# A change to a kernel

A Trainium2 kernel in raw Bass. Each change is traced through the code before it is run; then its result is given, and at the end why.

## The kernel

This version passes the check below. Parts that the changes do not touch are left out, as marked.

~~~python
from contextlib import ExitStack
import math
import concourse.bass as bass
from concourse import mybir
F32 = mybir.dt.float32
F32R = mybir.dt.float32r
I32 = mybir.dt.int32
U32 = mybir.dt.uint32
ALU = mybir.AluOpType
ACT = mybir.ActivationFunctionType
AX_X = mybir.AxisListType.X
P = 128
BANK = 512
# ... lines 14 to 17 left out
def resid_stack_kernel(nc, x, lengths, languages, labels, codebook, log_dt, C_ri, log_A_real, A_imag, D_skip,
                       W1, Wr, A_lang, B_lang, W2, A_lab, B_lab, W3, scale_log, A3_lora, B3_lora, out):
    B, H, L = x.shape
    N = A_imag.shape[1]
    NC = L // P
    E, R, _ = A_lang.shape
    ER = E * R
    NL, _, RL = A_lab.shape
    LR = NL * RL
    R3 = A3_lora.shape[0]
    K_CODES = codebook.shape[0]
    HB = 2
    TILES = H // HB
    SPAN = 32
    LOWC = ER + E + LR
    C_H, C_LOG, C_LOW = L, L + ER, L + ER + E
    MW = L + LOWC
    EW = L + ER
    KP = 2 * P
    PARTS = P // SPAN
    MULT = SPAN + 2 * PARTS + 2
    assert (B, N, ER, LR, HB * B, L // SPAN) == (64, 64, 128, 160, P, SPAN)
    MT = EW // P
    kpad = nc.dram_tensor("kpad", [H, 2, KP], F32, kind="Internal").ap()
    cursor = [(nc.sbuf_base + 31) // 32 * 32]
    def place(name, shape, dt, at=None):
        off = cursor[0] if at is None else at
        size = 4 * math.prod(shape[1:])
        t = nc.alloc_sbuf_tensor_at(name, shape, dt, offset=off)
        cursor[0] = off + (size + 31) // 32 * 32
        return t
    QUARTERS = 4
    QO = L // QUARTERS
    QT_TILES = QO // P
    QCOLS = QT_TILES * L
    ident = place("ident", [P, P], F32)
    iota = place("iota", [P, K_CODES], F32)
# ... lines 55 to 65 left out
    region_carry = cursor[0]
    QT = place("QT", [P, NC, EW], F32)
# ... lines 68 to 73 left out
    cursor[0] = after_lowrank
    Bw3 = place("Bw3", [P, NC, 3 * RL], F32)
    A3 = [place("A3a", [P, NC, QO], F32)]
    region_q = cursor[0]
# ... lines 78 to 92 left out
    E1 = place("E1", [P, NC, EW], F32, at=region_m)
    A2 = place("A2", [P, NC, L], F32)
    LA = place("LA", [P, NC, NL, RL], F32)
    W2s = place("W2s", [P, 2, L], F32)
    B3s = place("B3s", [2 * R3, L], F32R)
    A3hh = place("A3hh", [2 * R3, L], F32R)
    A3lo = place("A3lo", [2 * R3, L], F32R)
    assert cursor[0] <= region_carry, (cursor[0], region_carry)
    A3.append(place("A3b", [P, NC, QO], F32, at=region_lowrank))
    m32 = place("m32", [P, 2, QO], F32)
# ... lines 103 to 110 stand in the diff
    turns = place("turns", [P, H, MULT], F32)
    rem = place("rem", [P, H, MULT], F32)
# ... lines 113 to 119 left out
    Kl = place("Kl", [H, P], F32R)
    assert cursor[0] <= region_q + 4 * (5 * QCOLS + 2 * 1024)
# ... lines 122 to 137 stand in the diff
    len_f = place("len_f", [P, B], F32)
    ids_i = place("ids_i", [P, 2], I32)
    ids_f = place("ids_f", [P, 2], F32)
    lidx = place("lidx", [P, NC, B], F32)
    zpad = place("zpad", [H, 2, P], F32)
    cbw = place("cbw", [P, 4, K_CODES], F32)
# ... lines 144 to 149 stand in the diff
    at_quant2, at_quant3 = (region_q + 4 * (n * QCOLS + 2 * 1024) for n in (5, 6))
    X = place("X", [P, HB, HB * NC, SPAN], F32, at=at_quant2)
    XT = place("XT", [P, HB, HB * NC, SPAN], F32)
    assert cursor[0] <= at_quant3
    QB = place("QB", [P, HB, PARTS, SPAN], F32, at=at_quant3)
# ... lines 155 to 170 left out
    SL_ROWS = NC // HB
# ... lines 172 to 182 left out
    with ExitStack() as ctx:
        bank = [ctx.enter_context(nc.psum_tensor(f"bank{n}", [P, BANK], F32)) for n in range(8)]
        def sem(name):
            return ctx.enter_context(nc.semaphore(name))
        ld_kgen, ld_codes, ld_ids, ld_d = sem("ld_kgen"), sem("ld_codes"), sem("ld_ids"), sem("ld_d")
        ld_b3, ld_a3, ld_rank, ld_blang, ld_la = sem("ld_b3"), sem("ld_a3"), sem("ld_rank"), sem("ld_blang"), sem("ld_la")
        ld_w1, ld_scale = [sem(f"ld_w1_block{it}") for it in range(NC)], sem("ld_scale")
# ... lines 190 to 197 stand in the diff
        tab_rem, tab_sin, tab_pow, tab_out = sem("tab_rem"), sem("tab_sin"), sem("tab_pow"), sem("tab_out")
# ... lines 199 to 205 stand in the diff
        passed = {e: sem(f"waits_passed_{e}") for e in ("dve", "pool")}
        def hold(eng, name):
# ... lines 208 to 227 stand in the diff
        M_LAST = mno["m", LAST_Q, 0]
        KERN_IN = 6
# ... lines 230 to 233 left out
        def stage(j):
            return bank[jobno[j] % 2]
        def m_parts(q, mt):
            cols = slice(q * QO, (q + 1) * QO)
# ... lines 238 to 272 left out
        with nc.Block() as block:
            @block.sync
            def _(sp):
# ... lines 276 to 285 left out
                def load_within(i):
                    sp.wait_ge(t0_done, HB * i)
                    load_toep(i)
                def load_w2(ot):
                    sp.dma_start(W2s[:, ot % 2, :], W2[ot * P:(ot + 1) * P, :]).then_inc(ld_w2[ot % 2], 16)
# ... lines 291 to 319 stand in the diff
                for it in range(NC):
                    sp.dma_start(LA[:, it, :, :], A_lab[:, it * P:(it + 1) * P, :].rearrange("l i r -> i l r")).then_inc(ld_la, 16)
                def next_w3(q):
# ... lines 323 to 331 stand in the diff
                    next_w3(q)
                sp.wait_ge(stage_full, jobno["a3", 2, 3] + 1)
# ... lines 334 to 359 left out
            def _(pool):
# ... lines 361 to 386 left out
                def c_lo(i):
                    pool.wait_ge(ch_done, i + 1)
                    pool.tensor_tensor(Cl[:, :, :].rearrange("p h (k m) -> p h k m", k=PARTS), QC[:, :, :, :],
                                       Ch[:, :, :].bitcast(F32).rearrange("p h (k m) -> p h k m", k=PARTS), ALU.subtract).then_inc(cl_done, 1)
                n_step = [0]
                def step(ins):
                    n_step[0] += 1
# ... lines 394 to 399 stand in the diff
                pool.wait_ge(a3_pad, 1)
# ... lines 401 to 411 stand in the diff
                    step(pool.tensor_tensor(out, nx[:, 6, 0:w], b, ALU.add))
                def e1_diagonal(it):
                    pool.wait_ge(ld_w1[it], 16)
                    d = E1[:, it, it * P:(it + 1) * P]
                    pool.tensor_tensor(d, d, ident[:, :], ALU.add).then_inc(e1_ready, 1)
                def a2_diagonal(it):
                    pool.wait_ge(stage_free, jobno[("w2t", it, it // 4)] + 1)
                    d = A2[:, it, it * P:(it + 1) * P]
                    pool.tensor_tensor(d, d, ident[:, :], ALU.add).then_inc(a2_ready, 1)
                t = [nx[:, n, :] for n in range(6)]
# ... lines 422 to 456 stand in the diff
                madd(rem_n, turn_n, -TWO_PI[1], rem_n)
# ... lines 458 to 472 stand in the diff
                    if j == ("lap", MT - 1):
                        pool.wait_ge(lowrank_hi, 3)
                        pool.tensor_tensor(Ml[:, :, C_H:C_LOW], AT[:, :, :], Mh[:, :, C_H:C_LOW].bitcast(F32), ALU.subtract).then_inc(lowrank_lo, 1)
                        pool.tensor_tensor(Ml[:, :, C_LOW:MW], LAp[:, 0:NC, :], Mh[:, :, C_LOW:MW].bitcast(F32), ALU.subtract).then_inc(lowrank_lo, 1)
# ... lines 477 to 483 left out
                    elif name == "m":
# ... lines 485 to 487 left out
                        rows, hi, lo = m_parts(q, mt)
                        if mt == MT:
                            rows = slice(2 * RL, 3 * RL)
# ... lines 491 to 521 left out
            def _(pe):
# ... lines 523 to 592 left out
                def tile(i, next1, next2, next3, first=False):
# ... lines 594 to 611 left out
                        state_transpose(i + 3)
# ... lines 613 to 619 stand in the diff
                    for n in range(count):
                        last = one(stage(j), n)
                    last.then_inc(stage_full, 1)
                def scale_t():
                    pe.wait_ge(ld_scale, 16)
                    several(("scale",), NC, lambda ps, g: pe.transpose(ps[:, g * NC:(g + 1) * NC], scale8[:, g::NC], ident[0:NC, 0:NC]))
# ... lines 626 to 637 stand in the diff
                    factors = ((B3s[:, o:o + P], A3hh[:, cols]), (B3s[:, o:o + P], A3lo[:, cols]))
                    several(("delta", q, n), 2, lambda ps, m: pe.matmul(ps[:, :], *factors[m], start=(m == 0), stop=(m == 1)))
                def w2t(ot, half):
# ... lines 641 to 648 left out
                def codes():
# ... lines 650 to 655 left out
                def at(g):
# ... lines 657 to 660 left out
                def wrt():
                    several(("wrt",), NC, lambda ps, c: pe.transpose(ps[:, c * E:(c + 1) * E], Wr_nat[:, c * P:(c + 1) * P], ident[0:E, 0:E]))
                def qt0(part):
                    if part == 0:
                        pe.wait_ge(a2_ready, 1)
                        pe.wait_ge(stage_free, jobno[("w2t", 0, 1)] + 1)
# ... lines 667 to 688 stand in the diff
                    several(("lap", mt), NC, lambda ps, it: pe.matmul(
# ... lines 690 to 696 left out
                def kern(part):
# ... lines 698 to 701 left out
                    for h in range(part * H // 4, (part + 1) * H // 4):
                        last = pe.matmul(bank[2][0:SPAN, PARTS * h:PARTS * (h + 1)], Vt[:, h, :], X1T[:, h, 0:PARTS], start=True, stop=True)
# ... lines 704 to 757 left out
            def _(act):
# ... lines 759 to 839 left out
                def step(ins):
                    n_step[0] += 1
                    ins.then_inc(act_step, 1)
                    act.wait_ge(act_step, n_step[0])
# ... lines 844 to 846 left out
                def sines(k):
                    act.wait_ge(tab_rem, k + 1)
                    rows = slice(k * HH, (k + 1) * HH)
# ... lines 850 to 856 left out
                def state_columns():
# ... lines 858 to 862 left out
                    for hh, rows in enumerate((lo_n, hi_n)):
                        for n, (t, scale) in enumerate(((pow_r, 1.0), (pow_i, 1.0), (pow_i, -1.0))):
                            last = act.activation(coef[rows, :, :, n], t[rows, hh:H:HB, C_CHUNK:MULT], ACT.Copy, scale=scale)
                    last.then_inc(cols_ready, 1)
                def kernel_rows():
# ... lines 868 to 875 stand in the diff
                    step(act.activation(nat[:, 4, :], nat[:, 3, :], ACT.Sin, scale=0.5))
                    step(act.activation(nat[:, 5, :], nat[:, 3, :], ACT.Abs))
                    act.activation(nat[:, 6, :], nat[:, 5, :], ACT.Sin, bias=half_pi[0:H, 0:1], scale=-0.5).then_inc(nat_sin, 1)
                def init_quarter(q):
                    act.activation(qq[q][:, :, :].rearrange("p t k -> p (t k)"), cb[:, 0:1].to_broadcast([P, QCOLS]), ACT.Copy).then_inc(quant_init, 1)
                for j in order:
                    name, *which = j
# ... lines 883 to 897 stand in the diff
                        q, n = which
# ... lines 899 to 912 stand in the diff
                        take(j, tabs[:, :, :], stage(j)[:, 0:4 * H].rearrange("p (q h) -> p q h", q=4))
                    elif name == "at":
                        g = which[0]
# ... lines 916 to 936 stand in the diff
                        if mt == MT - 1:
                            act.wait_ge(stage_free, jobno[j] + 1)
                            act.activation(Mh[:, :, C_H:C_LOW], AT[:, :, :], ACT.Copy).then_inc(lowrank_hi, 1)
                            act.activation(Mh[:, :, C_LOW:MW], LAp[:, 0:NC, :], ACT.Copy).then_inc(lowrank_hi, 1)
# ... lines 941 to 946 left out
                    else:
                        q, mt = which
                        n = mno[j]
                        rows, hi, _ = m_parts(q, mt)
# ... lines 951 to 997 left out
            def _(dve):
# ... lines 999 to 1057 left out
                    def step(ins):
                        done[0] += 1
                        ins.then_inc(gate_step, 1)
                        dve.wait_ge(gate_step, GATE_STEPS * i + done[0])
# ... lines 1062 to 1139 left out
                def step(ins):
                    n_step[0] += 1
                    ins.then_inc(dve_step, 1)
                    dve.wait_ge(dve_step, n_step[0])
                def exp_to(dst, src, rows, w):
                    t = [ex[0:rows, n, 0:w] for n in range(6)]
                    bits = ex_bits[0:rows, 0:w]
                    step(dve.tensor_scalar(t[0], src, -87.0, 88.0, ALU.max, ALU.min))
                    step(dve.tensor_scalar(t[1], t[0], 1.0 / math.log(2.0), MAGIC, ALU.mult, ALU.add))
                    step(dve.tensor_scalar(t[2], t[1], MAGIC, None, ALU.subtract))
                    step(dve.scalar_tensor_tensor(t[3], t[2], -LN2_HI, t[0], ALU.mult, ALU.add))
                    step(dve.scalar_tensor_tensor(t[4], t[2], -LN2_LO, t[3], ALU.mult, ALU.add))
                    step(dve.tensor_scalar(t[5], t[4], 1.0 / math.factorial(7), None, ALU.mult))
                    for n in range(6, 0, -1):
                        step(dve.scalar_tensor_tensor(t[5], t[5], 1.0 / math.factorial(n), t[4], ALU.add, ALU.mult))
                    step(dve.tensor_scalar(t[5], t[5], 1.0, None, ALU.add))
                    step(dve.tensor_scalar(bits, t[2], 127.0, float(1 << 23), ALU.add, ALU.mult))
                    step(dve.tensor_tensor(dst, t[5], bits.bitcast(F32), ALU.mult))
# ... lines 1158 to 1175 left out
                while s >= 1:
                    mid, below, above = (tau[:, a:a + K_CODES - 2 * s + 1:2 * s] for a in (s, 0, 2 * s))
# ... lines 1178 to 1183 stand in the diff
                s = 1
                while s < K_CODES:
                    step(dve.tensor_copy(b[:, 0:s], a[:, 0:s]))
                    step(dve.tensor_tensor(b[:, s:], a[:, s:], a[:, 0:K_CODES - s], ALU.add))
                    a, b = b, (w2 if b is w1 else w1)
                    s *= 2
# ... lines 1190 to 1204 stand in the diff
                step(dve.tensor_scalar(langbias[:, :], iota[:, 0:E], ids_f[:, 0:1], 5.0, ALU.is_equal, ALU.mult))
                dve.tensor_scalar(labsel[:, :], iota[:, 0:NL], ids_f[:, 1:2], None, ALU.is_equal).then_inc(early_done, 1)
# ... lines 1207 to 1254 stand in the diff
                step(dve.tensor_copy(held[:, 0:1], cb[:, 0:1]))
                step(dve.tensor_copy(held[:, 1:K_CODES], kept_code[:, 0:K_CODES - 1]))
# ... lines 1257 to 1263 left out
                def rise_from(k, at, vf, qf):
                    k = nc.s_assert_within(k, 0, K_CODES - 1, skip_runtime_bounds_check_because="k is below n_kept")
                    assert n_ch == 2
                    for c in range(n_ch):
                        dve.wait_ge(dve_step, at - 1 + c)
                        dve.tensor_scalar(step_t[:, c, :], vf[:, c * CH:(c + 1) * CH], kept_tau[:, bass.ds(k, 1)], rise[:, bass.ds(k, 1)],
                                          ALU.is_gt, ALU.mult).then_inc(dve_step, 1)
                    for c in range(n_ch):
# ... lines 1272 to 1277 stand in the diff
                    tiles = slice(q * QT_TILES, (q + 1) * QT_TILES)
                    vf, df, qf = (t[:, :, :].rearrange("p t k -> p (t k)") for t in (vq, dq[q % 2], qq[q]))
# ... lines 1280 to 1288 left out
                    base = n_step[0]
# ... lines 1290 to 1308 left out
                        dve.tensor_tensor(qq[q][:, t, :], qq[q][:, t, :], vq[:, t, :], ALU.add).then_inc(v_used, 1)
# ... lines 1310 to 1315 stand in the diff
                    rows = slice(half * HH, (half + 1) * HH)
# ... lines 1317 to 1325 left out
                for half in range(2):
                    rows = slice(half * HH, (half + 1) * HH)
                    sine, cosine, mag = theta[:, rows, :], turns[:, rows, :], expo[:, rows, :]
# ... lines 1329 to 1407 left out
~~~

## The check

Each version is built for the chip and then run in the instruction-level simulator with its race detector on. The run must end, and the outputs must be finite and agree with the reference within bounds. A version can fail by a data race, a semaphore race, a deadlock, NaN or inf, wrong values, a read of memory that it has not written, or a refusal by the build. The simulator fills memory that was never written with NaN and refuses most reads of bytes that still belong to an earlier tile.

## Change 1, to the kernel above

~~~diff
--- before.py
+++ after.py
@@ -103,8 +103,7 @@
     assert cursor[0] <= after_lowrank
     scale8 = place("scale8", [NC, P * NC], F32, at=region_q + 4 * (4 * QCOLS + 2 * 1024))
     B3n = place("B3n", [P, NC, R3], F32, at=region_q + 4 * (5 * QCOLS + 2 * 1024))
-    B3raw = place("B3raw", [2 * R3, L], F32, at=region_q + 4 * (6 * QCOLS + 2 * 1024))
-    A3raw = place("A3raw", [2 * R3, L], F32)
+    A3raw = place("A3raw", [2 * R3, L], F32, at=region_q + 4 * (6 * QCOLS + 2 * 1024))
     HH = H // 2
     C_U, C_W, C_CHUNK = slice(SPAN, SPAN + PARTS), slice(SPAN + PARTS, SPAN + 2 * PARTS), SPAN + 2 * PARTS
     theta = place("theta", [P, H, MULT], F32, at=region_q)
@@ -122,16 +121,7 @@
     at_turns, at_expo = region_q + 4 * H * MULT, region_q + 12 * H * MULT
     toep = place("toep", [P, HB, 2, P], F32R, at=at_turns)
     Vt = place("Vt", [P, H, SPAN], F32, at=region_q - 4 * NC * QO)
-    nat = place("nat", [H, 16, N], F32, at=region_carry + 4 * 2 * EW)
-    logs = place("logs", [H, 1 + N], F32)
-    exps = place("exps", [H, 1 + N], F32)
-    c_in = place("c_in", [H, N, 2], F32)
-    nat4 = place("nat4", [H, 4, 2 * N], F32)
-    ex = place("ex", [P, 6, H], F32)
-    ex_bits = place("ex_bits", [P, H], I32)
-    nx = place("nx", [H, 7, 1 + N], F32)
-    nx_bits = place("nx_bits", [H, 1 + N], I32)
-    A_nat = place("A_nat", [P, L], F32)
+    A_nat = place("A_nat", [P, L], F32, at=region_carry + 4 * 2 * EW)
     Wr_nat = place("Wr_nat", [E, L], F32)
     BwIn = place("BwIn", [P, NC, RL], F32)
     len_i = place("len_i", [P, B], I32)
@@ -144,6 +134,16 @@
     cbs = place("cbs", [P, 4], F32)
     codesT = place("codesT", [K_CODES, 3, P], F32)
     sel = place("sel", [K_CODES, K_CODES], F32)
+    cursor[0] = max(cursor[0], region_carry + 4 * 5 * EW)
+    nat = place("nat", [H, 16, N], F32)
+    logs = place("logs", [H, 1 + N], F32)
+    exps = place("exps", [H, 1 + N], F32)
+    c_in = place("c_in", [H, N, 2], F32)
+    nat4 = place("nat4", [H, 4, 2 * N], F32)
+    ex = place("ex", [P, 6, H], F32)
+    ex_bits = place("ex_bits", [P, H], I32)
+    nx = place("nx", [H, 7, 1 + N], F32)
+    nx_bits = place("nx_bits", [H, 1 + N], I32)
     assert cursor[0] <= region_carry + 4 * NC * EW
     CB = NC * B
     SB = CB - B
@@ -190,8 +190,8 @@
         ld_c = sem("ld_c")
         ld_w2, ld_w3 = [sem("ld_w2a"), sem("ld_w2b")], [sem(f"ld_w3_tile{t}") for t in range(QT_TILES)]
         kpad_stored = sem("kpad_stored")
-        consts_ready, pool_step, bw_ready, e1_ready, a2_ready = (
-            sem("consts_ready"), sem("pool_step"), sem("bw_ready"), sem("e1_ready"), sem("a2_ready"))
+        ident_ready, consts_ready, pool_step, bw_ready, e1_ready, a2_ready = (
+            sem("ident_ready"), sem("consts_ready"), sem("pool_step"), sem("bw_ready"), sem("e1_ready"), sem("a2_ready"))
         dve_step, act_step, stage_full, stage_free = sem("dve_step"), sem("act_step"), sem("stage_full"), sem("stage_free")
         places_ready, sel_ready, early_done = sem("places_ready"), sem("sel_ready"), sem("early_done")
         nat_rem, nat_sin, nat4_ready = sem("nat_rem"), sem("nat_sin"), sem("nat4_ready")
@@ -199,7 +199,7 @@
         exp_ready, exp_done, cols_ready, a3_pad = sem("exp_ready"), sem("exp_done"), sem("cols_ready"), sem("a3_pad")
         kern_full, kern_taken, kernT_full = sem("kern_full"), sem("kern_taken"), sem("kernT_full")
         kf_ready, kh_ready, kl_ready = sem("kf_ready"), sem("kh_ready"), sem("kl_ready")
-        b3_hi, b3_lo = sem("b3_hi"), sem("b3_lo")
+        b3t_full, b3_hi, b3_lo, qt0_full = sem("b3t_full"), sem("b3_hi"), sem("b3_lo"), sem("qt0_full")
         quant_init, quant_done, v_used = sem("quant_init"), sem("quant_done"), sem("v_used")
         qt_full, qt_free, a3_ready = sem("qt_full"), sem("qt_free"), sem("a3_ready")
         m_full, m_taken, m_lo, lowrank_hi, lowrank_lo = sem("m_full"), sem("m_taken"), sem("m_lo"), sem("lowrank_hi"), sem("lowrank_lo")
@@ -208,20 +208,21 @@
             eng.sem_inc(passed[name], 1)
         def deltas(q):
             return [("delta", q, n) for n in range(2 * QT_TILES)]
-        order = [("scale",), ("b3t", 0), ("b3t", 1), ("w2t", 0, 0), ("w2t", 0, 1), ("qt0", 0), ("codesT",)] + deltas(0)
-        order += [("qt0", 1), ("codes",)]
-        between = {1: [("nat4",), ("at", 0), ("at", 1), ("wrt",)] + deltas(1)[:2], 2: deltas(1)[2:], 5: deltas(2)[:2], 6: deltas(2)[2:]}
-        for kt in range(NC):
+        order = [("w2t", 0, 0), ("w2t", 0, 1), ("scale",), ("b3t", 0), ("b3t", 1), ("qt0", 0)] + deltas(0)
+        order += [("codesT",), ("qt0", 1), ("codes",), ("w2t", 1, 0), ("w2t", 1, 1)]
+        order += [("qt", 1, 0), ("qt", 0, 1), ("w2t", 2, 0), ("w2t", 2, 1), ("qt", 1, 1), ("at", 0), ("at", 1), ("wrt",)] + deltas(1)[:2]
+        between = {2: deltas(1)[2:], 4: [("nat4",)], 5: deltas(2)[:2], 6: deltas(2)[2:]}
+        for kt in range(2, NC):
             if kt + 1 < NC:
                 order += [("w2t", kt + 1, 0), ("w2t", kt + 1, 1)]
-            order += [("qt", kt)] + between.get(kt, [])
+            order += [("qt", kt, 0), ("qt", kt, 1)] + between.get(kt, [])
         order += deltas(3)[:2] + [("a3", 0, n) for n in range(4)] + [("lap", mt) for mt in range(MT)] + deltas(3)[2:]
         for q in range(QUARTERS):
             for mt in range(MT + 1):
                 order += [("m", q, mt)]
                 if q + 1 < QUARTERS and mt in (3, 5, 7, 8):
                     order += [("a3", q + 1, (3, 5, 7, 8).index(mt))]
-        jobs = [j for j in order if j[0] not in ("qt0", "qt", "m")]
+        jobs = [j for j in order if j[0] not in ("b3t", "qt0", "qt", "m")]
         jobno = {j: n for n, j in enumerate(jobs)}
         mno = {j: n for n, j in enumerate(j for j in order if j[0] == "m")}
         LAST_Q = QUARTERS - 1
@@ -291,29 +292,29 @@
                 def load_w3(q, t):
                     sp.dma_start(vq[:, t, :], W3[q * QO + t * P:q * QO + (t + 1) * P, :]).then_inc(ld_w3[t], 16)
                 sp.dma_start(cb[:, :], bass.AP(codebook.tensor, 0, [[0, P], [1, K_CODES]])).then_inc(ld_codes, 16)
-                sp.dma_start(logs[:, 0:1], log_dt.rearrange("(h a) -> h a", a=1)).then_inc(ld_kgen, 16)
-                sp.dma_start(logs[:, 1:1 + N], log_A_real).then_inc(ld_kgen, 16)
-                sp.dma_start(nat[:, 0, :], A_imag).then_inc(ld_kgen, 16)
-                sp.dma_start(B3n[:, :, :], B3_lora.rearrange("(p t) r -> p t r", t=NC)).then_inc(ld_b3, 16)
                 sp.dma_start(scale8[:, :], scale_log.rearrange("(t p) g a -> t (p g a)", p=P)).then_inc(ld_scale, 16)
-                for n in range(2):
-                    sp.dma_start(A3raw[n * R3:(n + 1) * R3, :], A3_lora).then_inc(ld_a3, 16)
-                load_w2(0)
-                sp.dma_start(c_in[:, :, :], C_ri).then_inc(ld_c, 16)
+                for it in range(NC):
+                    sp.dma_start(E1[:, it, 0:L], W1[it * P:(it + 1) * P, :]).then_inc(ld_w1[it], 16)
+                for t in range(QT_TILES):
+                    load_w3(0, t)
+                load_w2(1)
                 sp.dma_start(len_i[:, :], bass.AP(lengths.tensor, 0, [[0, P], [1, B]])).then_inc(ld_ids, 16)
                 for hh in range(HB):
                     rows = slice(hh * B, (hh + 1) * B)
                     sp.dma_start(ids_i[rows, 0:1], languages.rearrange("(b a) -> b a", a=1)).then_inc(ld_ids, 16)
                     sp.dma_start(ids_i[rows, 1:2], labels.rearrange("(b a) -> b a", a=1)).then_inc(ld_ids, 16)
-                load_w2(1)
+                def next_w2(ot):
+                    sp.wait_ge(stage_full, jobno[("w2t", ot - 2, 1)] + 1)
+                    load_w2(ot)
+                next_w2(2)
                 for it in range(NC):
                     sp.dma_start(E1[:, it, L:EW].rearrange("p (e r) -> p e r", e=E),
                                  B_lang[:, it * P:(it + 1) * P, :].rearrange("e o r -> o e r")).then_inc(ld_blang, 16)
-                for t in range(QT_TILES):
-                    load_w3(0, t)
+                sp.dma_start(c_in[:, :, :], C_ri).then_inc(ld_c, 16)
                 sp.dma_start(A_nat[:, :], A_lang.rearrange("e r d -> (e r) d")).then_inc(ld_rank, 16)
                 sp.dma_start(Wr_nat[:, :], Wr).then_inc(ld_rank, 16)
                 sp.dma_start(BwIn[:, :, :], B_lab.rearrange("(t p) r -> p t r", p=P)).then_inc(ld_rank, 16)
+                next_w2(3)
                 sp.wait_ge(consts_ready, 1)
                 sp.dma_start(kpad[:, :, 0:P], zpad[:, :, :]).then_inc(kpad_stored, 16)
                 sp.dma_start(Drow[:, :], D_skip.rearrange("(a h) -> a h", a=1)).then_inc(ld_d, 16)
@@ -323,9 +324,8 @@
                     for t in range(QT_TILES):
                         sp.wait_ge(v_used, QT_TILES * (q - 1) + t + 1)
                         load_w3(q, t)
-                for ot in range(2, NC):
-                    sp.wait_ge(stage_full, jobno[("w2t", ot - 2, 1)] + 1)
-                    load_w2(ot)
+                for ot in range(4, NC):
+                    next_w2(ot)
                     if ot == 5:
                         next_w3(1)
                 for q in range(2, QUARTERS):
@@ -394,6 +394,8 @@
                     ins.then_inc(pool_step, 1)
                     pool.wait_ge(pool_step, n_step[0])
                 step(pool.memset(ident[:, :], 0.0))
+                pool.affine_select(out=ident[:, :], in_=ident[:, :], compare_op=ALU.not_equal, fill=1.0, base=0,
+                                   pattern=[[-1, P]], channel_multiplier=1).then_inc(ident_ready, 1)
                 step(pool.memset(half_pi[:, :], math.pi / 2))
                 step(pool.memset(zpad[:, :, :], 0.0))
                 pool.memset(A3lo[R3:, :].bitcast(F32), 0.0).then_inc(a3_pad, 1)
@@ -401,11 +403,12 @@
                 for t, pattern, base, multiplier in ((mrow[:, 0:SPAN], [[1, SPAN]], 0, 0), (mrow[:, C_U], [[SPAN, PARTS]], 0, 0),
                                                      (mrow[:, C_W], [[-SPAN, PARTS]], P - SPAN + 1, 0),
                                                      (mrow[:, C_CHUNK:MULT], [[P, 2]], P, 0),
-                                                     (iota[:, :], [[1, K_CODES]], 0, 0), (lidx[:, :, :], [[P, NC], [0, B]], 0, 1)):
+                                                     (iota[:, :], [[1, K_CODES]], 0, 0)):
                     pool.iota(t, pattern=pattern, base=base, channel_multiplier=multiplier, allow_small_or_imprecise_dtypes=True)
-                pool.affine_select(out=ident[:, :], in_=ident[:, :], compare_op=ALU.not_equal, fill=1.0, base=0,
-                                   pattern=[[-1, P]], channel_multiplier=1).then_inc(consts_ready, 1)
+                pool.iota(lidx[:, :, :], pattern=[[P, NC], [0, B]], base=0, channel_multiplier=1,
+                          allow_small_or_imprecise_dtypes=True).then_inc(consts_ready, 1)
                 pool.wait_ge(consts_ready, 1)
+                pool.wait_ge(ident_ready, 1)
                 def madd(out, a, scale, b):
                     w = out.shape[1]
                     step(pool.tensor_scalar(nx[:, 6, 0:w], a, scale, None, ALU.mult))
@@ -422,35 +425,42 @@
                 def poly(n):
                     step(pool.tensor_scalar(t[5], t[5], 1.0 / math.factorial(n), None, ALU.add))
                     step(pool.tensor_tensor(t[5], t[5], t[4], ALU.mult))
+                e1_diagonal(0)
+                a2_diagonal(0)
+                e1_diagonal(1)
+                pool.wait_ge(e1_ready, 2)
+                pool.wait_ge(a2_ready, 1)
                 pool.wait_ge(ld_kgen, 48)
                 step(pool.tensor_scalar(t[0], logs[:, :], -87.0, 88.0, ALU.max, ALU.min))
                 step(pool.tensor_scalar(t[1], t[0], 1.0 / math.log(2.0), MAGIC, ALU.mult, ALU.add))
                 step(pool.tensor_scalar(t[2], t[1], MAGIC, None, ALU.subtract))
+                e1_diagonal(2)
+                pool.wait_ge(e1_ready, 3)
                 madd(t[3], t[2], -LN2_HI, t[0])
                 madd(t[4], t[2], -LN2_LO, t[3])
-                e1_diagonal(0)
-                pool.wait_ge(e1_ready, 1)
-                step(pool.tensor_scalar(t[5], t[4], 1.0 / math.factorial(7), None, ALU.mult))
-                for n in (6, 5, 4):
-                    poly(n)
-                e1_diagonal(1)
-                a2_diagonal(0)
-                e1_diagonal(2)
-                pool.wait_ge(e1_ready, 3)
-                pool.wait_ge(a2_ready, 1)
-                for n in (3, 2, 1):
-                    poly(n)
                 e1_diagonal(3)
                 pool.wait_ge(e1_ready, 4)
+                step(pool.tensor_scalar(t[5], t[4], 1.0 / math.factorial(7), None, ALU.mult))
+                poly(6)
+                e1_diagonal(4)
+                pool.wait_ge(e1_ready, 5)
+                poly(5)
+                poly(4)
+                e1_diagonal(5)
+                pool.wait_ge(e1_ready, 6)
+                poly(3)
+                poly(2)
+                e1_diagonal(6)
+                pool.wait_ge(e1_ready, 7)
+                poly(1)
                 step(pool.tensor_scalar(t[5], t[5], 1.0, None, ALU.add))
+                e1_diagonal(7)
+                pool.wait_ge(e1_ready, 8)
                 step(pool.tensor_scalar(nx_bits[:, :], t[2], 127.0, float(1 << 23), ALU.add, ALU.mult))
                 step(pool.tensor_tensor(exps[:, :], t[5], nx_bits[:, :].bitcast(F32), ALU.mult))
                 dt, dtA_re, dtA_im, rem_n, turn_n = exps[:, 0:1], nat[:, 1, :], nat[:, 2, :], nat[:, 3, :], nat[:, 7, :]
                 step(pool.tensor_scalar(dtA_re, exps[:, 1:1 + N], dt, -1.0, ALU.mult, ALU.mult))
                 step(pool.tensor_scalar(dtA_im, nat[:, 0, :], dt, None, ALU.mult))
-                e1_diagonal(4)
-                e1_diagonal(5)
-                pool.wait_ge(e1_ready, 6)
                 step(pool.tensor_scalar(turn_n, dtA_im, 1.0 / (2 * math.pi), MAGIC, ALU.mult, ALU.add))
                 step(pool.tensor_scalar(turn_n, turn_n, MAGIC, None, ALU.subtract))
                 madd(rem_n, turn_n, -TWO_PI[0], dtA_im)
@@ -458,15 +468,14 @@
                 step(pool.tensor_scalar(turn_n, turn_n, -TWO_PI[2], None, ALU.mult))
                 pool.tensor_tensor(rem_n, rem_n, turn_n, ALU.add).then_inc(nat_rem, 1)
                 pool.wait_ge(nat_rem, 1)
-                e1_diagonal(6)
-                e1_diagonal(7)
                 a2_diagonal(1)
                 pool.wait_ge(ld_blang, 16 * NC)
                 pool.tensor_scalar(E1[:, :, L:EW], E1[:, :, L:EW], 2.0, None, ALU.mult).then_inc(e1_ready, 1)
+                a2_diagonal(2)
                 pool.wait_ge(ld_rank, 48)
                 for n in range(3):
                     pool.tensor_scalar(Bw3[:, :, n * RL:(n + 1) * RL], BwIn[:, :, :], 0.5, None, ALU.mult).then_inc(bw_ready, 1)
-                for it in range(2, NC):
+                for it in range(3, NC):
                     a2_diagonal(it)
                 for j in order:
                     name, *which = j
@@ -613,7 +622,7 @@
                     if next2:
                         within(i + 2, 1)
                     low_out(i)
-                pe.wait_ge(consts_ready, 1)
+                pe.wait_ge(ident_ready, 1)
                 def several(j, count, one):
                     if jobno[j] >= 2:
                         pe.wait_ge(stage_free, jobno[j] - 1)
@@ -626,12 +635,13 @@
                 def b3t(g):
                     if g == 0:
                         pe.wait_ge(ld_b3, 16)
-                    several(("b3t", g), 4, lambda ps, n: pe.transpose(
-                        ps[0:R3, n * P:(n + 1) * P], B3n[:, 4 * g + n, :], ident[:, :]))
+                    for n in range(4):
+                        last = pe.transpose(bank[5 + g][0:R3, n * P:(n + 1) * P], B3n[:, 4 * g + n, :], ident[:, :])
+                    last.then_inc(b3t_full, 1)
                 def delta(q, n):
                     t, half = n // 2, n % 2
                     if q == 0 and n == 0:
-                        pe.wait_ge(b3_lo, 2)
+                        pe.wait_ge(b3_lo, 3)
                         pe.wait_ge(a3_pad, 1)
                     o = (q * QT_TILES + t) * P
                     cols = slice(half * BANK, (half + 1) * BANK)
@@ -667,22 +677,25 @@
                     for it in range(part * NC // 2, (part + 1) * NC // 2):
                         pe.wait_ge(e1_ready, it + 1)
                         for n in range(2):
-                            pe.matmul(bank[2 + n][:, :], A2[:, it, 0:P], E1[:, it, n * BANK:(n + 1) * BANK], start=(it == 0), stop=(it == NC - 1))
-                def qt(kt):
-                    pe.wait_ge(a2_ready, kt + 1)
-                    pe.wait_ge(stage_free, jobno[("w2t", kt, 1)] + 1)
-                    if kt >= 2:
-                        pe.wait_ge(qt_free, kt - 1)
+                            last = pe.matmul(bank[2 + n][:, :], A2[:, it, 0:P], E1[:, it, n * BANK:(n + 1) * BANK],
+                                             start=(it == 0), stop=(it == NC - 1))
+                    if part == 1:
+                        last.then_inc(qt0_full, 1)
+                def qt(kt, part):
+                    if part == 0:
+                        pe.wait_ge(a2_ready, kt + 1)
+                        pe.wait_ge(stage_free, jobno[("w2t", kt, 1)] + 1)
+                        if kt >= 2:
+                            pe.wait_ge(qt_free, kt - 1)
+                    elif kt == 0:
+                        pe.wait_ge(e1_ready, NC + 1)
                     s = 2 + 3 * (kt % 2)
-                    for n, (a, b) in enumerate(((0, BANK), (BANK, L), (L, EW))):
-                        if kt == 0 and a < L:
-                            continue
-                        if kt == 0:
-                            pe.wait_ge(e1_ready, NC + 1)
+                    for n, (a, b) in (((0, (0, BANK)), (1, (BANK, L))), ((2, (L, EW)),))[part]:
                         for it in range(NC):
                             last = pe.matmul(bank[s + n][:, 0:b - a], A2[:, it, kt * P:(kt + 1) * P], E1[:, it, a:b],
                                              start=(it == 0), stop=(it == NC - 1))
-                    last.then_inc(qt_full, 1)
+                    if part == 1:
+                        last.then_inc(qt_full, 1)
                 def lap(mt):
                     if mt == 0:
                         pe.wait_ge(ld_la, 16 * NC)
@@ -868,8 +881,13 @@
                     act.activation(Vt[lo_n, :, :], pow_r[lo_n, :, 0:SPAN], ACT.Copy)
                     act.activation(Vt[hi_n, :, :], pow_i[hi_n, :, 0:SPAN], ACT.Copy).then_inc(cols_ready, 1)
                 lo_n, hi_n = slice(0, N), slice(N, 2 * N)
-                for it in range(NC):
-                    act.dma_start(E1[:, it, 0:L], W1[it * P:(it + 1) * P, :]).then_inc(ld_w1[it], 16)
+                act.dma_start(W2s[:, 0, :], W2[0:P, :]).then_inc(ld_w2[0], 16)
+                act.dma_start(B3n[:, :, :], B3_lora.rearrange("(t p) r -> p t r", p=P)).then_inc(ld_b3, 16)
+                for n in range(2):
+                    act.dma_start(A3raw[n * R3:(n + 1) * R3, :], A3_lora).then_inc(ld_a3, 16)
+                act.dma_start(logs[:, 0:1], log_dt.rearrange("(h a) -> h a", a=1)).then_inc(ld_kgen, 16)
+                act.dma_start(logs[:, 1:1 + N], log_A_real).then_inc(ld_kgen, 16)
+                act.dma_start(nat[:, 0, :], A_imag).then_inc(ld_kgen, 16)
                 def nat_sine():
                     act.wait_ge(nat_rem, 1)
                     act.wait_ge(consts_ready, 1)
@@ -883,15 +901,10 @@
                     if name == "scale":
                         take(j, scale3[:, :, :].rearrange("p t g -> p g t"), stage(j)[:, 0:NC * NC].rearrange("p (g t) -> p g t", t=NC))
                     elif name == "b3t":
-                        blocks = slice(4 * which[0], 4 * which[0] + 4)
-                        act.wait_ge(stage_full, jobno[j] + 1)
-                        for rows in (slice(0, R3), slice(R3, 2 * R3)):
-                            last = act.activation(B3raw[rows, :].rearrange("r (p t) -> r t p", t=NC)[:, blocks, :],
-                                                  stage(j)[0:R3, :].rearrange("r (t p) -> r t p", t=4), ACT.Copy, scale=0.5)
-                        last.then_inc(stage_free, 1)
-                        if which[0] == 1:
-                            act.wait_ge(stage_free, jobno[j] + 1)
-                            act.activation(B3s[:, :], B3raw[:, :], ACT.Copy).then_inc(b3_hi, 1)
+                        g = which[0]
+                        act.wait_ge(b3t_full, g + 1)
+                        act.activation(B3s[0:R3, g * BANK:(g + 1) * BANK], bank[5 + g][0:R3, :], ACT.Copy, scale=0.5).then_inc(b3_hi, 1)
+                        if g == 1:
                             act.wait_ge(ld_a3, 32)
                             act.activation(A3hh[:, :], A3raw[:, :], ACT.Copy).then_inc(b3_hi, 1)
                     elif name == "delta":
@@ -899,14 +912,12 @@
                         if n == 0 and q >= 2:
                             act.wait_ge(quant_done, q - 1)
                         take(j, dq[q % 2][:, n // 2, n % 2 * BANK:(n % 2 + 1) * BANK], stage(j)[:, :])
-                        if (q, n) == (0, 2 * QT_TILES - 1):
-                            nat_sine()
-                            init_quarter(0)
                     elif name == "w2t":
                         ot, half = which
                         take(j, A2[:, 4 * half:4 * half + 4, ot * P:(ot + 1) * P], stage(j)[:, :].rearrange("p (t k) -> p t k", t=4))
                     elif name == "codesT":
                         take(j, codesT[:, :, :], stage(j)[0:K_CODES, 0:3 * P].rearrange("p (n k) -> p n k", n=3))
+                        init_quarter(0)
                     elif name == "codes":
                         take(j, steps[:, :, :], stage(j)[:, 0:2 * K_CODES].rearrange("p (n k) -> p n k", n=2))
                     elif name == "nat4":
@@ -916,21 +927,29 @@
                         take(j, AT[:, 4 * g:4 * g + 4, 0:ER], stage(j)[:, :].rearrange("p (c e) -> p c e", c=4))
                     elif name == "wrt":
                         take(j, AT[:, :, ER:ER + E], stage(j)[:, 0:NC * E].rearrange("p (c e) -> p c e", c=NC))
+                    elif name == "qt0":
+                        if which[0] == 1:
+                            act.wait_ge(qt0_full, 1)
+                            act.activation(QT[:, 0, 0:BANK], bank[2][:, :], ACT.Copy)
+                            act.activation(QT[:, 0, BANK:L], bank[3][:, :], ACT.Copy)
                     elif name == "qt":
-                        kt = which[0]
+                        kt, part = which
+                        if part == 0:
+                            continue
                         if kt == 2:
                             act.wait_ge(bw_ready, 3)
                             act.wait_ge(kpad_stored, 16)
                             act.wait_ge(early_done, 1)
                         s = 2 + 3 * (kt % 2)
                         act.wait_ge(qt_full, kt + 1)
-                        act.activation(QT[:, kt, 0:BANK], bank[s][:, :], ACT.Copy)
-                        act.activation(QT[:, kt, BANK:L], bank[s + 1][:, :], ACT.Copy)
+                        if kt > 0:
+                            act.activation(QT[:, kt, 0:BANK], bank[s][:, :], ACT.Copy)
+                            act.activation(QT[:, kt, BANK:L], bank[s + 1][:, :], ACT.Copy)
                         act.activation(QT[:, kt, L:EW], bank[s + 2][:, 0:ER], ACT.Copy).then_inc(qt_free, 1)
+                        if kt == 1:
+                            nat_sine()
                         if kt in (3, 4, 6):
                             init_quarter((3, 4, 6).index(kt) + 1)
-                    elif name == "qt0":
-                        pass
                     elif name == "lap":
                         mt = which[0]
                         take(j, LAp[:, mt, :], stage(j)[:, 0:LR])
@@ -1178,6 +1197,13 @@
                     step(dve.tensor_tensor(mid, mid, below, ALU.max))
                     step(dve.tensor_tensor(mid, mid, above, ALU.min))
                     s //= 2
+                for g in range(2):
+                    cols = slice(g * BANK, (g + 1) * BANK)
+                    dve.wait_ge(b3_hi, g + 1)
+                    dve.scalar_tensor_tensor(B3s[R3:2 * R3, cols], bank[5 + g][0:R3, :], 0.5, B3s[0:R3, cols].bitcast(F32),
+                                             ALU.mult, ALU.subtract).then_inc(b3_lo, 1)
+                dve.wait_ge(b3_hi, 3)
+                dve.tensor_tensor(A3lo[0:R3, :], A3raw[0:R3, :], A3hh[0:R3, :].bitcast(F32), ALU.subtract).then_inc(b3_lo, 1)
                 step(dve.tensor_tensor(w0, tau[:, 1:K_CODES + 1], tau[:, 0:K_CODES], ALU.is_gt))
                 step(dve.memset(w0[:, 0:1], 0.0))
                 a, b = w0, w1
@@ -1190,15 +1216,12 @@
                 step(dve.tensor_tensor(places, a, w0, ALU.mult))
                 step(dve.tensor_copy(n_steps[:, :], a[0:1, K_CODES - 1:K_CODES]))
                 dve.tensor_scalar(places, places, 1.0, None, ALU.subtract).then_inc(places_ready, 1)
-                for n, (lo_part, raw, hi_part) in enumerate(((B3s[R3:2 * R3, :], B3raw[R3:2 * R3, :], B3s[R3:2 * R3, :]),
-                                                             (A3lo[0:R3, :], A3raw[0:R3, :], A3hh[0:R3, :]))):
-                    dve.wait_ge(b3_hi, n + 1)
-                    dve.tensor_tensor(lo_part, raw, hi_part.bitcast(F32), ALU.subtract).then_inc(b3_lo, 1)
                 dve.wait_ge(stage_free, jobno[("scale",)] + 1)
                 flat = scale3[:, :, :].rearrange("p t g -> p (t g)")
                 exp_to(flat, flat, P, NC * NC)
                 step(dve.reciprocal(inv_scale3[:, :, :], scale3[:, :, :]))
                 dve.wait_ge(ld_ids, 80)
+                dve.wait_ge(consts_ready, 1)
                 step(dve.tensor_copy(len_f[:, :], len_i[:, :]))
                 step(dve.tensor_tensor(mask[:, :, :], lidx[:, :, :], len_f[:, :].unsqueeze(1).broadcast_to([P, NC, B]), ALU.is_lt))
                 step(dve.tensor_copy(ids_f[:, :], ids_i[:, :]))
@@ -1207,48 +1230,6 @@
                 dve.wait_ge(stage_free, jobno[("codesT",)] + 1)
                 dve.wait_ge(consts_ready, 1)
                 dve.tensor_scalar(sel[:, :], iota[0:K_CODES, :], codesT[:, 0, 0:1], None, ALU.is_equal).then_inc(sel_ready, 1)
-                dve.wait_ge(ld_kgen, 48)
-                dve.wait_ge(ld_c, 16)
-                dve.wait_ge(nat_rem, 1)
-                eA, Aim, dtA_re, dtA_im = exps[:, 1:1 + N], nat[:, 0, :], nat[:, 1, :], nat[:, 2, :]
-                exp_to(nat[:, 8, :], dtA_re, H, N)
-                dve.wait_ge(nat_sin, 1)
-                sh, ch, mag = nat[:, 4, :], nat[:, 6, :], nat[:, 8, :]
-                step(dve.scalar_tensor_tensor(nat[:, 9, :], sh, -2.0, sh, ALU.mult, ALU.mult))
-                step(dve.scalar_tensor_tensor(nat[:, 9, :], nat[:, 9, :], 1.0, mag, ALU.add, ALU.mult))
-                step(dve.tensor_scalar(nat[:, 9, :], nat[:, 9, :], 1.0, None, ALU.subtract))
-                step(dve.scalar_tensor_tensor(nat[:, 10, :], sh, 2.0, ch, ALU.mult, ALU.mult))
-                step(dve.tensor_tensor(nat[:, 10, :], nat[:, 10, :], mag, ALU.mult))
-                Er, Ei, Cr, Ci = nat[:, 9, :], nat[:, 10, :], c_in[:, :, 0], c_in[:, :, 1]
-                num_r, num_i, t0, t1, t2 = (nat[:, k, :] for k in (11, 12, 13, 14, 15))
-                step(dve.tensor_tensor(t0, Cr, Er, ALU.mult))
-                step(dve.tensor_tensor(t1, Ci, Ei, ALU.mult))
-                step(dve.tensor_tensor(num_r, t0, t1, ALU.subtract))
-                step(dve.tensor_tensor(t0, Cr, Ei, ALU.mult))
-                step(dve.tensor_tensor(t1, Ci, Er, ALU.mult))
-                step(dve.tensor_tensor(num_i, t0, t1, ALU.add))
-                step(dve.tensor_tensor(t0, eA, eA, ALU.mult))
-                step(dve.tensor_tensor(t1, Aim, Aim, ALU.mult))
-                step(dve.tensor_tensor(t0, t0, t1, ALU.add))
-                step(dve.reciprocal(t2, t0))
-                step(dve.tensor_tensor(t0, num_i, Aim, ALU.mult))
-                step(dve.tensor_tensor(t1, num_r, eA, ALU.mult))
-                step(dve.tensor_tensor(t0, t0, t1, ALU.subtract))
-                lo_n, hi_n = slice(0, N), slice(N, 2 * N)
-                step(dve.scalar_tensor_tensor(nat4[:, 2, lo_n], t0, 2.0, t2, ALU.mult, ALU.mult))
-                step(dve.scalar_tensor_tensor(nat4[:, 3, hi_n], t0, -2.0, t2, ALU.mult, ALU.mult))
-                step(dve.tensor_tensor(t0, num_r, Aim, ALU.mult))
-                step(dve.tensor_tensor(t1, num_i, eA, ALU.mult))
-                step(dve.tensor_tensor(t0, t0, t1, ALU.add))
-                step(dve.scalar_tensor_tensor(nat4[:, 3, lo_n], t0, 2.0, t2, ALU.mult, ALU.mult))
-                step(dve.scalar_tensor_tensor(nat4[:, 2, hi_n], t0, 2.0, t2, ALU.mult, ALU.mult))
-                for s in range(2):
-                    cols = slice(s * N, (s + 1) * N)
-                    step(dve.tensor_copy(nat4[:, 0, cols], dtA_re))
-                    last = dve.tensor_copy(nat4[:, 1, cols], dtA_im)
-                    if s == 0:
-                        step(last)
-                last.then_inc(nat4_ready, 1)
                 dve.wait_ge(stage_free, jobno[("codes",)] + 1)
                 kept_tau, kept_code = steps[:, 0, :], steps[:, 1, :]
                 held = step_t[:, 0, 0:K_CODES]
@@ -1272,6 +1253,49 @@
                         cols = slice(c * CH, (c + 1) * CH)
                         dve.wait_ge(dve_step, at + c + 1)
                         dve.tensor_tensor(qf[:, cols], qf[:, cols], step_t[:, c, :], ALU.add).then_inc(dve_step, 1)
+                def nat_rest():
+                    dve.wait_ge(ld_kgen, 48)
+                    dve.wait_ge(ld_c, 16)
+                    dve.wait_ge(nat_rem, 1)
+                    eA, Aim, dtA_re, dtA_im = exps[:, 1:1 + N], nat[:, 0, :], nat[:, 1, :], nat[:, 2, :]
+                    exp_to(nat[:, 8, :], dtA_re, H, N)
+                    dve.wait_ge(nat_sin, 1)
+                    sh, ch, mag = nat[:, 4, :], nat[:, 6, :], nat[:, 8, :]
+                    step(dve.scalar_tensor_tensor(nat[:, 9, :], sh, -2.0, sh, ALU.mult, ALU.mult))
+                    step(dve.scalar_tensor_tensor(nat[:, 9, :], nat[:, 9, :], 1.0, mag, ALU.add, ALU.mult))
+                    step(dve.tensor_scalar(nat[:, 9, :], nat[:, 9, :], 1.0, None, ALU.subtract))
+                    step(dve.scalar_tensor_tensor(nat[:, 10, :], sh, 2.0, ch, ALU.mult, ALU.mult))
+                    step(dve.tensor_tensor(nat[:, 10, :], nat[:, 10, :], mag, ALU.mult))
+                    Er, Ei, Cr, Ci = nat[:, 9, :], nat[:, 10, :], c_in[:, :, 0], c_in[:, :, 1]
+                    num_r, num_i, t0, t1, t2 = (nat[:, k, :] for k in (11, 12, 13, 14, 15))
+                    step(dve.tensor_tensor(t0, Cr, Er, ALU.mult))
+                    step(dve.tensor_tensor(t1, Ci, Ei, ALU.mult))
+                    step(dve.tensor_tensor(num_r, t0, t1, ALU.subtract))
+                    step(dve.tensor_tensor(t0, Cr, Ei, ALU.mult))
+                    step(dve.tensor_tensor(t1, Ci, Er, ALU.mult))
+                    step(dve.tensor_tensor(num_i, t0, t1, ALU.add))
+                    step(dve.tensor_tensor(t0, eA, eA, ALU.mult))
+                    step(dve.tensor_tensor(t1, Aim, Aim, ALU.mult))
+                    step(dve.tensor_tensor(t0, t0, t1, ALU.add))
+                    step(dve.reciprocal(t2, t0))
+                    step(dve.tensor_tensor(t0, num_i, Aim, ALU.mult))
+                    step(dve.tensor_tensor(t1, num_r, eA, ALU.mult))
+                    step(dve.tensor_tensor(t0, t0, t1, ALU.subtract))
+                    lo_n, hi_n = slice(0, N), slice(N, 2 * N)
+                    step(dve.scalar_tensor_tensor(nat4[:, 2, lo_n], t0, 2.0, t2, ALU.mult, ALU.mult))
+                    step(dve.scalar_tensor_tensor(nat4[:, 3, hi_n], t0, -2.0, t2, ALU.mult, ALU.mult))
+                    step(dve.tensor_tensor(t0, num_r, Aim, ALU.mult))
+                    step(dve.tensor_tensor(t1, num_i, eA, ALU.mult))
+                    step(dve.tensor_tensor(t0, t0, t1, ALU.add))
+                    step(dve.scalar_tensor_tensor(nat4[:, 3, lo_n], t0, 2.0, t2, ALU.mult, ALU.mult))
+                    step(dve.scalar_tensor_tensor(nat4[:, 2, hi_n], t0, 2.0, t2, ALU.mult, ALU.mult))
+                    for s in range(2):
+                        cols = slice(s * N, (s + 1) * N)
+                        step(dve.tensor_copy(nat4[:, 0, cols], dtA_re))
+                        last = dve.tensor_copy(nat4[:, 1, cols], dtA_im)
+                        if s == 0:
+                            step(last)
+                    last.then_inc(nat4_ready, 1)
                 per = 2 * n_ch
                 groups = QT_TILES * NC
                 for q in range(QUARTERS):
@@ -1310,6 +1334,8 @@
                     dve.wait_ge(v_used, QT_TILES * (q + 1))
                     step(dve.tensor_tensor(qg, qg, scale_g, ALU.mult))
                     dve.tensor_tensor(qf, qf, df, ALU.add).then_inc(quant_done, 1)
+                    if q == 0:
+                        nat_rest()
                 dve.wait_ge(quant_done, QUARTERS)
                 dve.wait_ge(stage_full, jobno[("a3", 1, 3)] + 1)
                 def angles(half):
~~~

### Trace

1. The hunks in order.
- SBUF: `B3raw` goes, and `A3raw` takes its address. `A_nat` now starts at `region_carry + 4*2*EW`, and `nat` through `nx_bits` move to the tail, starting at least at `4*5*EW`.
- New semaphores: `ident_ready`, `b3t_full`, `qt0_full`.
- `order` is rewritten, `qt` gets a part, and `b3t` leaves `jobs`.
- SP and ACT exchange loads, and `next_w2` is interleaved.
- Pool: `ident` is finished earlier, and the diagonals are moved.
- PE: `b3t` writes banks 5 and 6, and `qt` is split.
- ACT: `b3t`, `qt0`, `qt`, `nat_sine` and `init_quarter(0)` are changed.
- DVE: the b3 low parts move earlier, a `consts_ready` wait is added, and the nat algebra becomes `nat_rest` after quarter 0.

2. Space. The assert gives L=1024, so NC=8, EW=1152, N=64, and one QT row is 4608 B. If the cursor is already above 5 rows (23040 B), the end is exactly the old end, because only the order changed. If it is below, the moved group follows 23040 B. With H=64 (a likely value; H is not printed) it takes 4096+288+288+512+2048+1536+256+1824+288 = 11136 B, ending at 34176 of 36864. The assert holds under that H.

3. Is `nat` overwritten by QT too early? It starts no lower than row 5. ACT writes row 5 at `("qt",5,1)`. The order places `("nat4",)` after `("qt",4,1)`, and ACT's take of it needs PE's transposes, which need `nat4_ready` from the end of `nat_rest`. Pool's work and ACT's `nat_sine` (at kt=1) precede that through `nat_rem` and `nat_sin`. Row 5 comes after all readers.

4. Rows 2 to 4 now hold `A_nat`, `Wr_nat`, `BwIn`, the id buffers, `lidx`, `zpad`, `cbw` and perhaps `codesT` and `sel`. The `at` and `wrt` jobs are in `order` before `("qt",2,·)`, and ACT takes them first. `BwIn` is covered by `bw_ready` 3, `zpad` by `kpad_stored` 16, and the id buffers and `lidx` by `early_done`. `cbw`, `codesT` and `sel` are used up to the `codes` job, taken earlier. The readers of `cbs` are left out.

5. B3 layout. The load is now `"(t p) r -> p t r"`, so `B3n[p,t]` is row t*128+p. Block 4g+n is transposed into columns n*128.. of bank 5+g, and ACT writes it to `B3s[0:R3, g*512:(g+1)*512]` times 0.5. Column o is therefore row o of B3: the natural order that `delta` slices. DVE writes bank*0.5 minus the rounded high part to rows R3:2*R3. Both inputs start at partition 0, one in PSUM and one in SBUF, so the two-SBUF-input quadrant rule in the Trainium skill's VectorE page does not bite. High and low rows are both written before use.

6. Do banks 5 and 6 collide? The Trainium skill's PSUM page makes even ACT and DVE reads of one bank an error. For g=0, ACT reads bank 5 and increments `b3_hi`; DVE waits for g+1=1 before reading it. PE writes bank 6 meanwhile, a different bank. g=1 is alike with value 2. The next write of banks 5 and 6 is `qt(1,0)`, which has no `qt_free` wait. PE has by then passed `delta(0,0)`'s `pe.wait_ge(b3_lo, 3)`, and three increments exist: two low parts and `A3lo`. That wait covers both DVE reads and, through `b3_hi`, ACT's. Closed.

7. Banks 2 to 4. `qt0` part 1 ends with `qt0_full`; ACT copies banks 2 and 3. `qt(0,1)` writes bank 4 only. PE's order then gives `qt_full` 1 from `qt(0,1)` and 2 from `qt(1,1)`, matching ACT's `kt + 1`. `qt(2,0)` rewrites banks 2 and 3 after `qt_free` 1, which ACT raises on the bank 4 copy, behind the `qt0` copies in its strict FIFO. Middle trip kt=4 waits `qt_free` 3; last trip kt=7 waits 6. `("qt",0,0)` never appears.

8. E1 readiness. `qt0` waits 1 to 8 in turn, so `qt(1,0)` reads complete columns 0:L. The first to need value 9, from Pool's scaling of `L:EW`, is `qt(0,1)`. Pool issues exactly eight diagonals before it. The scaled bytes are disjoint from what `qt(1,0)` reads.

9. Deadlock at the start? PE begins with `w2t 0`, loaded by ACT on `ld_w2[0]`. Pool's `a2_diagonal(0)` waits `stage_free` 1, job 0. SP's `next_w2(2)` needs `w2t(0,1)`, preceded by nothing SP loads later. `ld_ids` is issued before that wait, as are W1 and W3. `next_w2(3)` waits for `w2t(1,1)`; before it PE needs E1 diagonals, b3, places and `sel_ready`, none behind that wait. Pool's `a2_diagonal(2)` waits for `w2t(2,0)`; PE reaches it through `e1_ready` 9 and `a2_ready` 2, both given before. `ld_rank` is issued before `next_w2(3)`. No cycle.

10. Later: SP's `next_w3(1)` stands before the loads of W2 tiles 6 and 7 and needs `v_used` of quarter 0. Quarter 0 needs deltas(0), `codes` and `init_quarter(0)`, all earlier. `nat_rest` follows it and needs `nat_sin`, raised at kt=1. PE's `nat4` at kt=4 needs no W2 tile above 5. This closes as well.

11. Does `ld_w2[0]` race with two issuers? SP's tile 2 load follows `stage_full` of `w2t(0,1)`, reached after tile 0 was consumed, so its buffer and increments are ordered behind ACT's.

12. Constants. `affine_select` follows the stepped memset, and PE reads only `ident` at first, behind `ident_ready`. `iota` and `lidx` readers on DVE now have `dve.wait_ge(consts_ready, 1)`; `nat_sine` has one too. Pool waits for both.

13. `A3raw` and `B3n` sit in quarter buffers initialised at kt=6 and kt=4; `b3_lo` 3 already finished their readers before ACT took delta 0. `scale8` is read before kt=3. `init_quarter(0)` now comes later than before.

14. Step counts: `nat_rest` uses `step`, and the next quarter sets `base = n_step[0]` afresh. Whether omitted DVE lines use `lo_n` or other names now local to `nat_rest`, and how PE dispatches `qt` with two arguments, is left out; no printed line contradicts either.

15. The riskiest new access is `qt(1,0)` writing banks 5 and 6 without its own wait; `pe.wait_ge(b3_lo, 3)` in `delta(0,0)` closes it. Next is the relocated `nat`, closed by `nat4` before kt=5. No fault was found, so the forecast is that the version passes, with the left-out readers as residual risk.

Verdict before the run: it passes the check (chance of passing: 80 in 100).

### Result

The version passed the check. It also gave the right result on a Trainium2 chip.

## Why change 1 passed

A near version failed with a data race:

~~~text
RaceCondition: Single-core race (core 0)
READ(lidx_114) without proper synchronization with prior op WRITE(lidx_114) which is Pool instruction #16, but this READ is only synchronized with Pool instructions through #7.
Prior Instruction I-1075 :  PL Iota out=[dt.float32@lidx_114_set:[[512, 128], [1, 512]]] pattern=[[128, 8], [0, 64]] base=0 channel_multiplier=1  update:S[consts_ready]++1
Current Instruction I-3899 : DVE TensorTensor wait:S[dve_step]>=54 out=[dt.int32@mask_51_set:[[512, 128], [1, 512]]] in=[dt.float32@lidx_114_set:[[512, 128], [1, 512]], dt.float32@len_f_111_set:[[64, 128], [0, 8], [1, 64]]] op=AluOpType.is_lt  update:S[dve_step]++1
~~~

From that version to this one:

~~~diff
--- before.py
+++ after.py
@@ -1222,4 +1222,5 @@
                 step(dve.reciprocal(inv_scale3[:, :, :], scale3[:, :, :]))
                 dve.wait_ge(ld_ids, 80)
+                dve.wait_ge(consts_ready, 1)
                 step(dve.tensor_copy(len_f[:, :], len_i[:, :]))
                 step(dve.tensor_tensor(mask[:, :, :], lidx[:, :, :], len_f[:, :].unsqueeze(1).broadcast_to([P, NC, B]), ALU.is_lt))
~~~

The place most easily broken is the DVE read of `lidx` that builds `mask`.

In the old kernel `consts_ready` was raised by the `affine_select` on `ident`, issued after the `lidx` iota. PE waited for `consts_ready` before its transposes. DVE's `dve.wait_ge(stage_free, jobno[("scale",)] + 1)` therefore likely carried the order to DVE through PE and ACT.

The change cuts that path. `ident` is finished early under `ident_ready`, PE waits only for that, and the `lidx` iota now raises `consts_ready`. The scale wait then says nothing about `lidx`, and `ld_ids` counts only DMAs.

The near version differs only by lacking `dve.wait_ge(consts_ready, 1)` after the `ld_ids` wait. Its message names the pair: I-1075, Pool instruction #16, writes `lidx`; I-3899 reads it on DVE while synchronized with Pool only through #7. The later `consts_ready` wait before `sel` stands behind that read.

With the line present, DVE waits on the increment attached to the iota itself. The deciding rule comes from the code and the message: a cross-engine read needs a wait reaching its producer. The Trainium skill's GPSIMD page adds that a Pool instruction completes only when all eight cores are done.

The trace in hindsight. Step 12 decided it: it names the `lidx` and `iota` readers and quotes the closing wait, though it does not trace how the old order was lost through PE's `ident_ready`.

One false step. Step 13 says "`init_quarter(0)` now comes later than before"; in both orders it follows the 11th entry of `order`, formerly the fourth delta of quarter 0, now `codesT`.

Step 2's sum of 11136 B recounts correctly, but rests on a guessed H of 64; its end of 34176 B holds only if the cursor is also below 5 rows. Steps 4 and 14 leave readers of `cbs` and uses of local names to left-out lines; the passing run settles those doubts for the simulator, and the correct chip result shows no harm there.

To carry over. When a constants semaphore is split so that an engine can start on one constant early, check every reader of the other constants that was ordered only indirectly through that engine, and look for its own wait on the new producer.
